# A change to a kernel

A Trainium2 kernel in raw Bass. Each change is traced through the code before it is run; then its result is given, and at the end why.

## The inputs

From the reference program:

~~~python
kernel_name = 'mk_prb_d1_jaxref_r4_11364c'
_drawn_inputs = setup_inputs
def setup_inputs(seed: int=0):
    np.random.seed(seed)
    _w = jnp.asarray
    def _L0_attn_setup():
        import jax, jax.numpy as jnp
        import numpy as np
        DIM = 256
        HEADS = 16
        HEAD_DIM = DIM // HEADS
        B, S = (4, 1024)
        key = jax.random.key(seed)
        ks = jax.random.split(key, 8)
        sc = 1.0 / np.sqrt(DIM)
        return {'x': jax.random.normal(ks[0], (B, S, DIM), dtype=jnp.float32), 'Wq': jax.random.normal(ks[1], (DIM, DIM), dtype=jnp.float32) * sc, 'Wk': jax.random.normal(ks[2], (DIM, DIM), dtype=jnp.float32) * sc, 'Wv': jax.random.normal(ks[3], (DIM, DIM), dtype=jnp.float32) * sc, 'Wp': jax.random.normal(ks[4], (DIM, DIM), dtype=jnp.float32) * sc, 'bp': jnp.zeros((DIM,), dtype=jnp.float32), 'conv_w': jax.random.normal(ks[5], (DIM, 3), dtype=jnp.float32) * (1.0 / np.sqrt(3.0)), 'conv_b': jnp.zeros((DIM,), dtype=jnp.float32)}
    _L0_attn_in = _L0_attn_setup()
    def _L0_ffn_setup():
        import jax, jax.numpy as jnp
        import numpy as np
        DIM = 256
        HIDDEN = 768
        SCALE = 1.0 / 127.0
        def _dequant(w_int, dtype):
            return w_int.astype(dtype) * jnp.asarray(SCALE, dtype)
        key = jax.random.key(seed)
        k_x, k_g, k_u, k_d = jax.random.split(key, 4)
        x = jax.random.normal(k_x, (4, 512, DIM), dtype=jnp.float32)
        w_gate = jax.random.randint(k_g, (HIDDEN, DIM), -127, 128, dtype=jnp.int32)
        w_up = jax.random.randint(k_u, (HIDDEN, DIM), -127, 128, dtype=jnp.int32)
        w_down = jax.random.randint(k_d, (DIM, HIDDEN), -127, 128, dtype=jnp.int32)
        return {'x': x, 'w_gate': w_gate, 'w_up': w_up, 'w_down': w_down}
    _L0_ffn_in = _L0_ffn_setup()
    _d = {'L0_attn_x': _L0_attn_in['x'], 'L0_attn_Wq': _L0_attn_in['Wq'], 'L0_attn_Wk': _L0_attn_in['Wk'], 'L0_attn_Wv': _L0_attn_in['Wv'], 'L0_attn_Wp': _L0_attn_in['Wp'], 'L0_attn_bp': _L0_attn_in['bp'], 'L0_attn_conv_w': _L0_attn_in['conv_w'], 'L0_attn_conv_b': _L0_attn_in['conv_b'], 'L0_ffn_w_gate': _L0_ffn_in['w_gate'], 'L0_ffn_w_up': _L0_ffn_in['w_up'], 'L0_ffn_w_down': _L0_ffn_in['w_down']}
    _x0 = _d['L0_attn_x']
    _d['L0_attn_x'] = jax.random.normal(jax.random.fold_in(jax.random.key(seed), 1), (8, 1024, 256), dtype=_x0.dtype)
    del _x0
    return _d
def setup_inputs(seed=0):
    import zlib
    import numpy as np
    out = dict(_drawn_inputs(seed))
    spreads = {'L0_attn_bp': (0.0, 2.0), 'L0_attn_conv_b': (0.0, 2.0)}
    factors = {'L0_attn_Wq': 64.0,
     'L0_attn_Wk': 64.0,
     'L0_attn_Wv': 64.0,
     'L0_attn_Wp': 8.0,
     'L0_attn_conv_w': 8.0}
    for name, (base, spread) in spreads.items():
        noise = np.random.default_rng([zlib.crc32(name.encode()), seed]).standard_normal(out[name].shape)
        drawn = base * np.exp(spread * noise) if base else spread * noise
        out[name] = jnp.asarray(drawn.astype(out[name].dtype))
    for name, factor in factors.items():
        out[name] = (out[name] * factor).astype(out[name].dtype)
    return out
~~~

## The kernel

This version passes the check below. Parts that the changes do not touch are left out, as marked.

~~~python
from contextlib import ExitStack
import concourse.bass as bass
from concourse import mybir
ALU = mybir.AluOpType
ACT = mybir.ActivationFunctionType
AX = mybir.AxisListType
F32 = mybir.dt.float32
F16 = mybir.dt.float16
I32 = mybir.dt.int32
P = 128
CHUNK = 512
TILES = CHUNK // P
PAIR = 2 * P
BANK = 512
HEADS = 16
EPS = 1e-5
FFN_SCALE = 1.0 / 127.0
EXPONENT = 0x7F800000
EXACT_INT = 2048.0
X_UP = 2.0 ** 10
# ... lines 21 to 27 stand in the diff
Y_SPLIT = (2, 3)
Y_PROJECT = 4
def build(nc, x, wqT, wkT, wvT, wpT, bp, conv_w, conv_b, wgT, wuT, wdT, out):
    NB, S, D = x.shape
    HID = wgT.shape[1]
    KT = D // P
    J = HID // P
    HPB = HEADS // KT
    HD = D // HEADS
    CB = S // CHUNK
# ... lines 38 to 41 left out
    assert CB == 2 and KT == 2 and TILES == 4 and KT * D == BANK and KT * PAIR == BANK
    x_v = x.rearrange("b (c i p) d -> (b c) p i d", c=CB, p=P)
    out_v = out.rearrange("b (c i p) d -> (b c) p i d", c=CB, p=P)
    def at(b, c, per_step, k):
        return b * (CB * per_step) + (c * per_step + k)
    with ExitStack() as ctx:
        def sb(name, shape, dt=F32):
            return ctx.enter_context(nc.sbuf_tensor(name, shape, dt))
        def sem(name):
            return ctx.enter_context(nc.semaphore(name))
        names = ["q", "k", "v", "p"]
        w_raw = {n: sb(f"w{n}_raw", [P, KT, D]) for n in names}
        ffn_raw = {n: sb(f"w{n}_int", [P, HID * D // P], I32) for n in "gud"}
        kv_w = [sb(f"kv_w{h}", [P, KT, 2 * D], F16) for h in "hl"]
        q_w = [sb(f"q_w{h}", [P, KT, D], F16) for h in "hl"]
        p_w = [sb(f"p_w{h}", [P, KT, D], F16) for h in "hl"]
        g_w = [sb(f"g_w{h}", [P, KT, HID], F16) for h in "hl"]
        u_w = [sb(f"u_w{h}", [P, KT, HID], F16) for h in "hl"]
        d_w = [sb(f"d_w{h}", [P, J, D], F16) for h in "hl"]
# ... lines 61 to 64 left out
        bp_sb = sb("bp_sb", [P, D])
        ident = sb("ident", [P, P])
        head_mask = sb("head_mask", [P, P])
        half = sb("half", [P, TILES])
        GROUPS = [["k", "v", "q"], ["g", "u"], ["d", "cw", "cb", "p"]]
# ... lines 70 to 77 stand in the diff
        wide = sb("wide", [P, 3])
        gate_up_wide = sb("gate_up_wide", [P, 1])
        scales = sb("scales", [P, 14])
        def col(of, name):
            return of[:, COL[name]:COL[name] + 1]
        def group(of, g):
            return of[:, COL[GROUPS[g][0]]:COL[GROUPS[g][-1]] + 1]
        (q_down, k_down, q_flip, k_flip, y_up, attn_to_y, y_down, silu_in, h_mul, f_down,
         part_a, part_b, part_c, part_d) = (scales[:, i:i + 1] for i in range(14))
        x_in = sb("x_in", [P, CB, TILES, D])
        bn_raw = sb("bn_raw", [P, CB, TILES, 6])
        ln_tmp = sb("ln_tmp", [P, 5, TILES])
        neg_mean = sb("neg_mean", [P, CB, TILES])
        var_eps = sb("var_eps", [P, CB, TILES])
        rstd = sb("rstd", [P, CB, TILES])
        xn = sb("xn", [P, TILES, D])
        xb = sb("xb", [P, CB, TILES, D])
        xT = sb("xT", [P, CB, KT, CHUNK + 2])
        xn_h = sb("xn_h", [P, TILES, D], F16)
        xn_l = sb("xn_l", [P, TILES, D], F16)
        xh = sb("xh", [P, CB, TILES, KT, P], F16)
        xl = sb("xl", [P, CB, TILES, KT, P], F16)
        k_neg = sb("k_neg", [P, 2, 2, D])
        k_exp = sb("k_exp", [P, 2, 2, D])
        k_relu = sb("k_relu", [P, 2, 2, D])
        tap_part = [t[:, :, :, :].rearrange("p a b d -> p a (b d)") for t in (k_exp, k_relu)]
        k_sb = sb("k_sb", [P, TILES, D])
        v_sb = sb("v_sb", [P, TILES, KT * G, VW])
# ... lines 106 to 114 left out
        attn = sb("attn", [P, TILES, D])
# ... lines 116 to 124 left out
        res = sb("res", [P, CB, TILES, D])
        out_sb = sb("out_sb", [P, CB, TILES, D])
        ps = ctx.enter_context(nc.psum_tensor("ps", [P, 8, BANK], F32))
        def gate_bank(j):
            return 2 * ((j + 1) % 2)
        STATE = 6
        QKV = [4, 6]
        TURNED = [5, 7]
        MAX_BANK = [7, STATE, 7]
        SPREAD_COL = 2 * P
# ... lines 135 to 142 left out
        def halves(bank):
            return ps[:, bank, :].rearrange("p (k n) -> p k n", k=2)
# ... lines 145 to 148 left out
        maxed = [sem(f"group{g}_maxed") for g in range(len(GROUPS))]
        max_turned = [sem(f"group{g}_max_turned") for g in range(len(GROUPS))]
        max_found = [sem(f"group{g}_max_found") for g in range(len(GROUPS))]
        max_spread = [sem(f"group{g}_max_spread") for g in range(len(GROUPS))]
        reduced = [sem(f"group{g}_reduced") for g in range(len(GROUPS))]
        scaled = [sem(f"group{g}_scaled") for g in range(len(GROUPS))]
        small_op = sem("scale_steps")
        k_hi, v_hi, kv_lo, q_hi, q_lo = sem("k_hi"), sem("v_hi"), sem("kv_lo"), sem("q_hi"), sem("q_lo")
        p_hi, p_lo, d_hi, d_lo = sem("p_hi"), sem("p_lo"), sem("d_hi"), sem("d_lo")
        gate_up_hi, gate_up_lo = sem("gate_up_hi"), sem("gate_up_lo")
        gate_up_seen, down_seen = sem("gate_up_wide_seen"), sem("down_wide_seen")
        taps_made = sem("taps_made")
# ... lines 161 to 166 stand in the diff
        bn_squared, bn_var = sem("bn_squared"), sem("bn_var")
        rstd_ready, xn_ready = sem("rstd_ready"), sem("xn_ready")
        bias_in, sums_due, norms_due = sem("bias_loaded"), sem("sums_due"), sem("norms_due")
        xb_filled = [sem(f"xb{c}_filled") for c in range(CB)]
# ... lines 171 to 198 left out
        def _(sp):
            def load_weights(n, w, raw):
                sp.dma_start(raw, w.rearrange("(k p) n -> p k n", p=P)).then_inc(w_in[n], 16)
            def ffn_rows(n, w):
                return ffn_raw[n][:, :].rearrange("p (k n) -> p k n", n=w.shape[1])
            def turn(b, c, pairs, slot):
                for tokens, channels, ready, turned in pairs:
                    sp.wait_ge(ready, at(b, c, 2, 0))
                    sp.sem_inc(turns_due, 1)
# ... lines 208 to 212 left out
            sp.dma_start(x_in[:, 0, 0:2, :], x_v[0][:, 0:2, :]).then_inc(first_x[0], 16)
# ... lines 214 to 216 left out
            sp.dma_start(x_in[:, 1, :, :], x_v[1]).then_inc(x_loaded[1], 16)
# ... lines 218 to 222 left out
            sp.dma_start(bp_sb[:, :], bp.rearrange("(o n) -> o n", o=1).broadcast_to([P, D])).then_inc(bias_in, 16)
            def fill_bias(c):
                sp.dma_start(xb[:, c, :, :],
                             bp_sb[:, :].unsqueeze(1).broadcast_to([P, TILES, D])).then_inc(xb_filled[c], 16)
# ... lines 227 to 232 left out
            def store_pair(b, c, p):
                tiles = slice(2 * p, 2 * p + 2)
                sp.wait_ge(out_ready, at(b, c, 2, p + 1))
                sp.dma_start(out_v[b * CB + c][:, tiles, :], out_sb[:, c, tiles, :]).then_inc(out_stored[c], 16)
            def step(b, c, attend, ahead):
                if not (isinstance(b, int) and b == NB - 1):
# ... lines 239 to 241 left out
                    sp.dma_start(x_in[:, c, :, :], x_v[CB * b + (c + CB)]).then_inc(x_loaded[c], 16)
# ... lines 243 to 257 left out
        def _(pool):
            def add_x(b, c):
                pool.wait_ge(xb_filled[c], b * 16 + 16)
                pool.sem_inc(sums_due, 1)
                pool.dma_start(xb[:, c, :, :], x_v[CB * b + c], accum_op=ALU.add).then_inc(xb_summed[c], 16)
# ... lines 263 to 265 left out
            def layernorm(b, c):
                pool.wait_ge(ln_ready, at(b, c, 1, 1))
                nc.gpsimd.tensor_tensor(rstd[:, c, :], var_eps[:, c, :], half[:, :], ALU.pow).then_inc(rstd_ready, 1)
                pool.wait_ge(rstd_ready, at(b, c, 1, 1))
                if isinstance(b, int) and b == 0:
# ... lines 271 to 273 left out
                pool.sem_inc(norms_due, 1)
                for i in range(TILES):
# ... lines 276 to 278 left out
            def put_xT(b, c):
                pool.wait_ge(xh_turned, at(b, c, 16, 0))
                pool.wait_ge(xl_turned, at(b, c, 16, 0))
                if isinstance(b, int) and b == 0:
# ... lines 283 to 285 left out
                if c == 1:
                    nc.gpsimd.tensor_tensor(xT[:, 0, :, CHUNK + 1:CHUNK + 2], xh[:, 1, 0, :, 0:1],
                                            xl[:, 1, 0, :, 0:1], ALU.add)
                    nc.gpsimd.tensor_tensor(xT[:, 1, :, 0:1], xh[:, 0, TILES - 1, :, P - 1:P],
                                            xl[:, 0, TILES - 1, :, P - 1:P], ALU.add)
                nc.gpsimd.tensor_tensor(xT[:, c, :, 1:1 + CHUNK].rearrange("p k (i t) -> p i k t", i=TILES),
                                        xh[:, c, :, :, :], xl[:, c, :, :, :], ALU.add).then_inc(xT_ready, 1)
            nc.gpsimd.memset(half[:, :], -0.5).then_inc(consts, 1)
            nc.gpsimd.memset(ones[:, :], 1.0).then_inc(consts, 1)
            nc.gpsimd.memset(ident[:, :], 0.0).then_inc(consts, 1)
# ... lines 296 to 300 left out
            nc.gpsimd.affine_select(out=ident[:, :], in_=ident[:, :], compare_op=ALU.not_equal, fill=1.0,
                                    base=0, pattern=[[-1, P]], channel_multiplier=1).then_inc(consts, 1)
            hm = head_mask[:, :].rearrange("p (h e) -> p h e", h=HPB)
            nc.gpsimd.affine_select(out=hm, in_=hm, compare_op=ALU.is_ge, fill=0.0, base=0,
                                    pattern=[[-HD, HPB], [0, HD]], channel_multiplier=1).then_inc(consts, 1)
            pool.wait_ge(consts, 6)
# ... lines 307 to 313 stand in the diff
            pool.wait_ge(first_xh, 1)
            nc.gpsimd.tensor_tensor(xl[:, 0, :, :, :], xT[:, 0, :, 1:1 + CHUNK].rearrange("p k (i t) -> p i k t", i=TILES),
                                    xh[:, 0, :, :, :], ALU.subtract).then_inc(first_xl, 1)
            def first_keys(p):
                pool.wait_ge(k_parts, p + 1)
                nc.gpsimd.tensor_tensor(k_sb[:, 2 * p:2 * p + 2, :], k_exp[:, p, :, :], k_relu[:, p, :, :],
                                        ALU.add).then_inc(k_ready, 1)
            def first_middle_taps():
                pool.wait_ge(taps_made, 2)
                pool.sem_inc(norms_due, 1)
                pool.wait_ge(xT_ready, 1)
                for k in range(KT):
                    nc.gpsimd.tensor_scalar(local[:, k, 0:CHUNK], xT[:, 0, k, 1:1 + CHUNK], cw[:, k, 1:2],
                                            cb[:, k:k + 1], ALU.mult, ALU.add).then_inc(mid_tap, 1)
            pool.wait_ge(gate_up_seen, 1)
            pool.sem_inc(norms_due, 1)
            pool.wait_ge(gate_up_hi, 3)
            first_keys(0)
            def step(b, c, attend, ahead):
                if ahead:
                    nb, ncx = (b, 1) if c == 0 else (b + 1, 0)
                    layernorm(nb, ncx)
                    if isinstance(b, int) and b == 0 and c == 0:
                        first_keys(1)
                        for p in range(2):
                            if p == 1:
                                pool.wait_ge(max_spread[2], 1)
                                pool.sem_inc(norms_due, 1)
                            pool.wait_ge(xn_h_ready, p + 1)
                            tiles = slice(2 * p, 2 * p + 2)
                            nc.gpsimd.tensor_tensor(xn_l[:, tiles, :], xn[:, tiles, :], xn_h[:, tiles, :],
                                                    ALU.subtract).then_inc(xn_l_ready, 1)
                        pool.wait_ge(scaled[2], 1)
                        pool.sem_inc(norms_due, 1)
                        nc.gpsimd.tensor_scalar(d_w[0][:, D_BY_ACT:J, :],
                                                ffn_raw["d"][:, D_BY_ACT * D:J * D].rearrange("p (k n) -> p k n", n=D),
                                                col(scale_up, "d"), None, ALU.mult).then_inc(d_hi, 1)
                        add_x(0, 0)
                    add_x(nb, ncx)
                    if isinstance(b, int) and b == 0 and c == 0:
# ... lines 354 to 358 left out
            for side, done, before in ((0, left_tap, mid_tap), (1, conv_done, left_tap)):
                for k in range(KT):
# ... lines 361 to 363 left out
                    nc.gpsimd.tensor_tensor(here, here, tap_part[side][:, k, :], ALU.add).then_inc(done, 1)
            for p in range(2):
                cols = slice(p * PAIR, (p + 1) * PAIR)
                pool.wait_ge(yh_ready, at(NB - 1, 0, 2, p + 1))
                nc.gpsimd.tensor_tensor(yl[:, :, cols], y[:, :, cols], yh[:, :, cols],
                                        ALU.subtract).then_inc(yl_ready, 1)
        @block.scalar
        def _(act):
            def x_high(b, c, pairs=(0, 1)):
                for p in pairs:
# ... lines 374 to 376 left out
                    tiles = slice(2 * p, 2 * p + 2)
                    nc.scalar.activation(xn_h[:, tiles, :], xn[:, tiles, :], ACT.Copy).then_inc(xn_h_ready, 1)
            act.dma_start(x_in[:, 0, 2:TILES, :], x_v[0][:, 2:TILES, :]).then_inc(first_x[1], 16)
            for n, w in (("k", wkT), ("v", wvT)):
                act.dma_start(w_raw[n][:, :, :], w.rearrange("(k p) n -> p k n", p=P)).then_inc(w_in[n], 16)
            nc.scalar.preload_act_table(ACT.Exp)
            def high(dst, src, name, done):
                g = [name in names for names in GROUPS].index(True)
                act.wait_ge(scaled[g], 1)
                nc.scalar.activation(dst, src, ACT.Copy, scale=col(scale_up, name)).then_inc(done, 1)
# ... lines 387 to 391 left out
            nc.scalar.activation(xh[:, 0, :, :, :], xT[:, 0, :, 1:1 + CHUNK].rearrange("p k (i t) -> p i k t", i=TILES),
                                 ACT.Copy).then_inc(first_xh, 1)
            def middle_tap(b, c, k):
                if k == 0:
                    if isinstance(b, int) and b == 0:
# ... lines 397 to 406 left out
            def y_high(b, c, p):
                cols = slice(p * PAIR, (p + 1) * PAIR)
                act.wait_ge(y_ready, at(b, c, 2, p + 1))
                nc.scalar.activation(yh[:, :, cols], y[:, :, cols], ACT.Copy).then_inc(yh_ready, 1)
            def step(b, c, attend, ahead):
                past = not (isinstance(b, int) and b == 0 and c == 0)
                def key_parts(p):
                    bank = 2 * p
                    act.wait_ge(kv_done, at(b, c, 2, p + 1))
                    if past:
                        act.wait_ge(k_ready, at(b, c - 1, 2, p + 1))
                    nc.scalar.activation(k_neg[:, p, :, :], ps[:, bank:bank + 2, 0:D], ACT.Relu,
                                         scale=k_flip if past else -1.0 / X_UP).then_inc(k_flipped, 1)
                    nc.scalar.activation(k_relu[:, p, :, :], ps[:, bank:bank + 2, 0:D], ACT.Relu,
                                         scale=k_down if past else 1.0 / X_UP)
                    if not past and p == 0:
                        high(q_w[0][:, :, :], w_raw["q"][:, :, :], "q", q_hi)
                    if past:
                        act.wait_ge(acc_done, at(b, c - 1, 2, p + 1))
                    elif p == 0:
                        act.wait_ge(ones_made, 3)
                    for i in range(2):
                        ins = nc.scalar.activation(v_sb[:, 2 * p + i, :, 0:GROUP],
# ... lines 430 to 437 stand in the diff
                def query_parts():
                    act.wait_ge(q_done, at(b, c, 1, 1))
                    if past and not (isinstance(b, int) and b == 0):
                        act.wait_ge(q_ready, at(b, c - 1, 1, 1))
                    bank = 0 if past else FIRST_Q
                    nc.scalar.activation(q_neg[:, :, :], ps[:, bank:bank + 2, :], ACT.Relu,
                                         scale=q_flip).then_inc(q_flipped, 1)
                    act.wait_ge(q_flipped, at(b, c, 1, 1))
                    nc.scalar.activation(q_exp[:, :, :] if past else q_sb[:, 0, :, :], q_neg[:, :, :], ACT.Exp,
                                         scale=-1.0).then_inc(q_parts, 1)
                def silu(j):
                    act.wait_ge(gu_done, at(b, c, J, j + 1))
                    if past or j >= 2:
                        act.wait_ge(hid_ready, at(b, c, J, j - 1))
                    nc.scalar.activation(act_g[:, j % 2, :], ps[:, gate_bank(j), :], ACT.Silu,
                                         scale=silu_in).then_inc(silu_ready, 1)
                def hidden_high(j):
                    act.wait_ge(hid_ready, at(b, c, J, j + 1))
                    if past and j == 0:
                        act.wait_ge(down_done, at(b, c - 1, 2, 2))
                    nc.scalar.activation(hh[:, j, :], hid[:, j % 2, :], ACT.Copy).then_inc(hh_ready, 1)
                if past:
                    if not (isinstance(b, int) and b == 0):
                        act.wait_ge(xT_ready, at(b, c, 1, 0))
# ... lines 462 to 467 stand in the diff
                nc.scalar.preload_act_table(ACT.Silu)
                for j in range(J):
                    silu(j)
                    if past:
                        if j == 2 and not attend:
                            high(p_w[0][:, :, :], w_raw["p"][:, :, :], "p", p_hi)
                        if j >= 1:
                            hidden_high(j - 1)
                    elif j == 0:
                        high(kv_w[0][:, :, D:2 * D], w_raw["v"][:, :, :], "v", v_hi)
# ... lines 478 to 480 left out
                    elif j == 2:
                        x_high(0, 1, (1,))
                        hidden_high(1)
                        high(kv_w[0][:, :, 0:D], w_raw["k"][:, :, :], "k", k_hi)
                    elif j == 4:
                        high(d_w[0][:, 0:D_BY_ACT, :],
                             ffn_raw["d"][:, 0:D_BY_ACT * D].rearrange("p (k n) -> p k n", n=D), "d", d_hi)
# ... lines 488 to 494 left out
                    if past and ahead and j == (X_SPLIT if attend else FIRST_X_SPLIT):
# ... lines 496 to 503 left out
                if ahead:
                    nc.scalar.preload_act_table(ACT.Exp)
                    if not past:
                        query_parts()
                        nc.scalar.activation(first_q_relu, ps[:, FIRST_Q:FIRST_Q + 2, :], ACT.Relu,
# ... lines 509 to 513 left out
            run(act, step)
            act.wait_ge(out_ready, NB * CB * 2 + 1)
            act.dma_start(out_v[NB * CB - 1][:, 3, :], out_sb[:, 1, 3, :]).then_inc(out_stored[1], 16)
        @block.vector
# ... lines 518 to 545 stand in the diff
                    dve.wait_ge(xl_turned, at(b, c, 16, -16))
                tiles = slice(2 * p, 2 * p + 2)
                nc.vector.tensor_tensor(xn_l[:, tiles, :], xn[:, tiles, :], xn_h[:, tiles, :],
                                        ALU.subtract).then_inc(xn_l_ready, 1)
            ops = [0]
            def scale_op(ins):
                ops[0] += 1
                ins.then_inc(small_op, 1)
                dve.wait_ge(small_op, ops[0])
# ... lines 555 to 563 stand in the diff
                pow_, up = group(power, g), group(scale_up, g)
                scale_op(nc.vector.tensor_scalar(group(over_all, g), ps[:, MAX_BANK[g], SPREAD_COL:SPREAD_COL + len(GROUPS[g])], TINY, None,
                                                 ALU.max))
                scale_op(nc.vector.tensor_scalar(pow_.bitcast(I32), group(over_all, g).bitcast(I32), EXPONENT, None,
                                                 ALU.bitwise_and))
                scale_op(nc.vector.reciprocal(up, pow_))
                scale_op(nc.vector.tensor_scalar(up, up, W_UP, None, ALU.mult))
            def maximum(n, src, dims):
                g = [n in names for names in GROUPS].index(True)
                nc.vector.tensor_reduce(col(maxima, n), src, dims, ALU.max,
                                        apply_absolute_value=True).then_inc(maxed[g], 1)
            def weight_maximum(n):
                dve.wait_ge(w_in[n], 16)
                if n in w_raw:
                    maximum(n, w_raw[n][:, :, :], AX.XY)
                else:
                    maximum(n, ffn_raw[n][:, :], AX.X)
            def low(dst, src, name, hi, halved, n, done):
                dve.wait_ge(halved, n)
                nc.vector.scalar_tensor_tensor(out=dst, in0=src, scalar=col(scale_up, name), in1=hi, op0=ALU.mult,
                                               op1=ALU.subtract).then_inc(done, 1)
            def ffn_blocks(n, k):
                return ffn_raw[n][:, :].rearrange("p (k n) -> p k n", k=k)
            def gate_up_high(n, w, src):
                nc.vector.tensor_scalar(w, src, col(scale_up, n), None, ALU.mult).then_inc(gate_up_hi, 1)
            def feature_scales(n, flip, down):
                nc.vector.tensor_scalar(flip, col(power, n), -1.0 / (X_UP * W_UP), None, ALU.mult)
# ... lines 591 to 611 stand in the diff
                nc.vector.tensor_scalar(h_mul, col(scale_up, "g"), H_DOWN / W_UP, None, ALU.mult).then_inc(scaled[1], 1)
                scale_op(nc.vector.tensor_scalar(wide[:, 0:2], group(over_all, 1), EXACT_INT, None, ALU.is_gt))
                nc.vector.tensor_reduce(gate_up_wide[:, :], wide[:, 0:2], AX.X, ALU.max).then_inc(gate_up_seen, 1)
            def gate_up_low_halves():
                dve.wait_ge(gate_up_seen, 1)
                with dve.If(dve.value_load(gate_up_wide[0:1, 0:1].bitcast(I32))):
                    for n, w in (("g", g_w), ("u", u_w)):
                        low(w[1][:, :, :], ffn_blocks(n, KT), n, w[0][:, :, :], gate_up_hi, 3, gate_up_lo)
            def late_maxima():
                weight_maximum("p")
                dve.wait_ge(small_in, 32)
                maximum("cw", cw_raw[:, :, :], AX.XY)
                maximum("cb", cb_raw[:, :], AX.X)
            def down_scales():
                powers(2)
                scale_op(nc.vector.scalar_tensor_tensor(out=part_d, in0=col(power, "g"),
                                                        scalar=FFN_SCALE ** 2 / (H_DOWN * X_UP * W_UP * W_UP),
                                                        in1=col(power, "u"), op0=ALU.mult, op1=ALU.mult))
                nc.vector.tensor_scalar(wide[:, 2:3], col(over_all, "d"), EXACT_INT, None,
                                        ALU.is_gt).then_inc(down_seen, 1)
                nc.vector.tensor_tensor(f_down, part_d, col(power, "d"), ALU.mult).then_inc(scaled[2], 1)
            def down_low_half():
                dve.wait_ge(down_seen, 1)
                with dve.If(dve.value_load(wide[0:1, 2:3].bitcast(I32))):
                    low(d_w[1][:, :, :], ffn_blocks("d", J), "d", d_w[0][:, :, :], d_hi, 2, d_lo)
            def projection_scales():
                nc.vector.scalar_tensor_tensor(out=y_down, in0=col(power, "p"), scalar=2 * W_UP ** -2, in1=part_b,
                                               op0=ALU.mult, op1=ALU.mult)
            def attention_scales():
                scale_op(nc.vector.scalar_tensor_tensor(out=part_b, in0=col(power, "v"), scalar=4.0,
                                                        in1=col(power, "cw"), op0=ALU.mult, op1=ALU.add))
                scale_op(nc.vector.scalar_tensor_tensor(out=part_a, in0=part_b, scalar=64.0,
                                                        in1=col(power, "cb"), op0=ALU.mult, op1=ALU.add))
# ... lines 645 to 647 left out
                scale_op(nc.vector.tensor_scalar(y_up, part_c, W_UP / 2, None, ALU.mult))
                nc.vector.tensor_tensor(cb[:, :], cb_raw[:, :], y_up.broadcast_to([P, KT]), ALU.mult).then_inc(taps_made, 1)
                nc.vector.scalar_tensor_tensor(out=cw[:, :, :], in0=cw_raw[:, :, :], scalar=1.0 / X_UP,
                                               in1=y_up.unsqueeze(2).broadcast_to([P, KT, 3]), op0=ALU.mult,
                                               op1=ALU.mult).then_inc(taps_made, 1)
# ... lines 653 to 656 left out
            def normalise(b, c, p, banks):
# ... lines 658 to 667 left out
                nc.vector.tensor_tensor(
# ... lines 669 to 671 left out
                    ALU.mult).then_inc(attn_ready, 1)
            def put_y(b, c, p, banks):
# ... lines 674 to 680 left out
                nc.vector.scalar_tensor_tensor(out=y[:, :, cols], in0=halves(banks[p]), scalar=attn_to_y,
                                               in1=local[:, :, c * CHUNK + p * PAIR:c * CHUNK + (p + 1) * PAIR],
                                               op0=ALU.mult, op1=ALU.add).then_inc(y_ready, 1)
            def y_low(b, c, p):
                cols = slice(p * PAIR, (p + 1) * PAIR)
                dve.wait_ge(yh_ready, at(b, c, 2, p + 1))
                nc.vector.tensor_tensor(yl[:, :, cols], y[:, :, cols], yh[:, :, cols],
                                        ALU.subtract).then_inc(yl_ready, 1)
            def output(b, c, p, banks):
# ... lines 690 to 693 left out
                nc.vector.scalar_tensor_tensor(out=out_sb[:, c, 2 * p:2 * p + 2, :], in0=halves(banks[p]),
                                               scalar=y_down, in1=res[:, c, 2 * p:2 * p + 2, :],
                                               op0=ALU.mult, op1=ALU.add).then_inc(out_ready, 1)
            def last_output(banks):
# ... lines 698 to 700 left out
                for i in range(2):
                    nc.vector.scalar_tensor_tensor(out=out_sb[:, 1, 2 + i, :], in0=ps[:, banks[1], i * D:(i + 1) * D],
                                                   scalar=y_down, in1=res[:, 1, 2 + i, :],
                                                   op0=ALU.mult, op1=ALU.add).then_inc(out_ready, 1)
            def tap(b, c, k, side):
# ... lines 706 to 708 left out
                nc.vector.scalar_tensor_tensor(out=here, in0=xT[:, c, k, side:side + CHUNK],
                                               scalar=cw[:, k, side:side + 1], in1=here,
                                               op0=ALU.mult, op1=ALU.add).then_inc(done, 1)
            def step(b, c, attend, ahead):
                past = not (isinstance(b, int) and b == 0 and c == 0)
# ... lines 714 to 716 left out
                def put_k(p):
# ... lines 718 to 720 left out
                    nc.vector.tensor_tensor(k_sb[:, 2 * p:2 * p + 2, :], k_exp[:, p, :, :], k_relu[:, p, :, :],
                                            ALU.add).then_inc(k_ready, 1)
# ... lines 723 to 729 left out
                def put_first_q():
                    dve.wait_ge(q_parts, 1)
                    dve.wait_ge(q_read, 1)
                    nc.vector.tensor_tensor(q_sb[:, 0, :, :], q_sb[:, 0, :, :], first_q_relu,
                                            ALU.add).then_inc(q_ready, 1)
                def put_q(b, c):
                    dve.wait_ge(q_parts, at(b, c, 1, 1))
                    dve.wait_ge(q_read, at(b, c, 1, 1))
                    nc.vector.tensor_tensor(q_sb[:, c, :, :], q_exp[:, :, :], q_relu[:, :, :],
                                            ALU.add).then_inc(q_ready, 1)
                def put_state():
                    dve.wait_ge(acc_done, at(b, c, 2, 2))
                    acc = ps[:, STATE, 0:KT * VW].rearrange("p (k n) -> p k n", k=KT)
# ... lines 743 to 745 left out
                    if isinstance(b, int) and b == 0:
                        dve.wait_ge(consts, 7)
                    dve.wait_ge(acc_kept, at(b, c, 1, 0))
                    nc.vector.tensor_tensor(whole_acc[:, :, :], first_acc[:, :, :], acc, ALU.add).then_inc(acc_kept, 1)
                    dve.wait_ge(acc_kept, at(b, c, 1, 1))
                    nc.vector.tensor_tensor(
# ... lines 752 to 754 left out
                        .broadcast_to([P, KT, G, GROUP]), ALU.mult)
                    nc.vector.tensor_tensor(state[:, :, P:AW],
                                            whole_acc[:, :, GROUP:VW].broadcast_to([P, KT, HPB]),
                                            head_mask[:, 0:P:HD].unsqueeze(1).broadcast_to([P, KT, HPB]),
                                            ALU.mult).then_inc(state_ready, 1)
                def hidden(j):
                    dve.wait_ge(silu_ready, at(b, c, J, j + 1))
                    if past or j >= 2:
                        dve.wait_ge(hl_ready, at(b, c, J, j - 1))
                    nc.vector.scalar_tensor_tensor(out=hid[:, j % 2, :], in0=act_g[:, j % 2, :], scalar=h_mul,
                                                   in1=ps[:, gate_bank(j) + 1, :], op0=ALU.mult,
                                                   op1=ALU.mult).then_inc(hid_ready, 1)
                def hidden_low(j):
                    dve.wait_ge(hh_ready, at(b, c, J, j + 1))
                    nc.vector.tensor_tensor(hl[:, j, :], hid[:, j % 2, :], hh[:, j, :],
                                            ALU.subtract).then_inc(hl_ready, 1)
                def put_res(p, banks):
                    dve.wait_ge(down_done, at(b, c, 2, p + 1))
                    dve.wait_ge(xb_summed[c], b * 16 + 16)
                    if attend:
                        dve.wait_ge(out_ready, at(b - 1, c, 2, p + 1))
                    nc.vector.scalar_tensor_tensor(out=res[:, c, 2 * p:2 * p + 2, :], in0=halves(banks[p]),
                                                   scalar=f_down, in1=xb[:, c, 2 * p:2 * p + 2, :],
# ... lines 778 to 783 stand in the diff
                    gate_up_low_halves()
                    hidden(0)
                    weight_maximum("d")
                    hidden(1)
# ... lines 788 to 790 left out
                    across(2)
# ... lines 792 to 803 left out
                    low(kv_w[1][:, :, 0:D], w_raw["k"][:, :, :], "k", kv_w[0][:, :, 0:D], k_hi, 1, kv_lo)
                    low(kv_w[1][:, :, D:2 * D], w_raw["v"][:, :, :], "v", kv_w[0][:, :, D:2 * D], v_hi, 1, kv_lo)
# ... lines 806 to 895 left out
        def _(pe):
            def tiles_of(bank):
                return ps[:, bank, :].rearrange("p (i t) -> p i t", i=TILES)
# ... lines 899 to 906 left out
            def warm(n):
                for _ in range(n):
                    nc.tensor.matmul(ps[:, 3, 0:P], ident[:, :], ident[:, :], start=True, stop=True)
            def turn_maxima(g):
                pe.wait_ge(maxed[g], len(GROUPS[g]))
                if g == 2:
                    pe.wait_ge(scaled[0], 1)
                nc.tensor.transpose(ps[0:len(GROUPS[g]), MAX_BANK[g], 0:P], group(maxima, g),
                                    ident[:, :]).then_inc(max_turned[g], 1)
# ... lines 916 to 922 stand in the diff
                    pe.wait_ge(first_normed, 1)
                else:
                    pe.wait_ge(xn_ready, 2)
                for i in range(2):
                    for k in range(KT):
                        ins = nc.tensor.transpose(ps[:, FIRST_TURNED[p], k * PAIR + i * P:k * PAIR + (i + 1) * P],
                                                  xn[:, 2 * p + i, k * P:(k + 1) * P], ident[:, :])
                ins.then_inc(first_turned, 1)
            def project_first(p, i, n):
                pe.wait_ge(first_xT, p + 1)
                pe.wait_ge(w_in[n], 16)
                t, half = 2 * p + i, "kv".index(n)
                for k in range(KT):
                    ins = nc.tensor.matmul(ps[:, t, half * D:(half + 1) * D], xT[:, 0, k, 1 + t * P:1 + (t + 1) * P],
                                           w_raw[n][:, k, :], start=(k == 0), stop=(k == KT - 1))
                if (i, n) == (1, "v"):
# ... lines 939 to 945 stand in the diff
                    pe.wait_ge(q_ready, at(b, c, 1, 1))
                for i in (2 * p, 2 * p + 1):
                    for k in range(KT):
                        ins = nc.tensor.matmul(ps[:, banks[p] + i % 2, k * AW:(k + 1) * AW], q_sb[:, c, k, i * P:(i + 1) * P],
                                               state[:, k, :], start=True, stop=True)
                ins.then_inc(qkv_done, 1)
            def transpose_attn(b, c, p, banks):
                pe.wait_ge(attn_ready, at(b, c, 2, p + 1))
                for i in range(2):
                    for k in range(KT):
                        ins = nc.tensor.transpose(ps[:, banks[p], k * PAIR + i * P:k * PAIR + (i + 1) * P],
                                                  attn[:, 2 * p + i, k * P:(k + 1) * P], ident[:, :])
                ins.then_inc(yT_done, 1)
            def project_y(b, c, p, banks):
                pe.wait_ge(yl_ready, at(b, c, 2, p + 1))
                for i in range(2):
                    t = slice((2 * p + i) * P, (2 * p + i + 1) * P)
                    ins = three(ps[:, banks[p], i * D:(i + 1) * D], lambda s, k: (yh, yl)[s][:, k, t],
                                lambda m, k: p_w[m][:, k, :])
                ins.then_inc(wp_done, 1)
            def step(b, c, attend, ahead):
                zero = isinstance(b, int) and b == 0
                past = not (zero and c == 0)
# ... lines 969 to 1006 left out
                def project_q():
                    if past:
                        pe.wait_ge(v_ready, at(b, c, 2, 1))
                    else:
                        pe.wait_ge(first_xl, 1)
                        pe.wait_ge(q_hi, 1)
                        pe.wait_ge(q_lo, 1)
# ... lines 1014 to 1018 left out
                def gate_up(j):
# ... lines 1020 to 1032 left out
                    with pe.If(is_wide["gate_up"]):
                        pe.wait_ge(gate_up_lo, 2)
                        for n, w in enumerate((g_w, u_w)):
# ... lines 1036 to 1038 left out
                    for n, w in enumerate((g_w, u_w)):
# ... lines 1040 to 1043 left out
                def down(p, banks):
                    def both(h, w, j, start=False, stop=False):
                        for i in range(2):
                            t = slice((2 * p + i) * P, (2 * p + i + 1) * P)
                            ins = nc.tensor.matmul(ps[:, banks[p], i * D:(i + 1) * D], h[:, j, t], w[:, j, :],
# ... lines 1049 to 1066 left out
                            both(hh, d_w[1], j)
                    for j in range(J - 2, J):
                        ins = low_half(j)
                    ins.then_inc(down_done, 1)
# ... lines 1071 to 1085 stand in the diff
                    is_wide["gate_up"] = pe.value_load(gate_up_wide[0:1, 0:1].bitcast(I32))
                    pe.wait_ge(gate_up_hi, 3)
                    gate_up(0)
                    gate_up(1)
# ... lines 1090 to 1092 left out
                    turn_maxima(2)
                    accumulate(1)
                    spread_maxima(2)
# ... lines 1096 to 1119 left out
                if isinstance(b, int) and b == 1 and c == 0:
# ... lines 1121 to 1134 left out
                else:
                    first, second = 0, 1
# ... lines 1137 to 1181 left out
~~~

## The check

Each version is built for the chip and then run in the instruction-level simulator with its race detector on. The run must end, and the outputs must be finite and agree with the reference within bounds. A version can fail by a data race, a semaphore race, a deadlock, NaN or inf, wrong values, a read of memory that it has not written, or a refusal by the build. The simulator fills memory that was never written with NaN and refuses most reads of bytes that still belong to an earlier tile. The race detector takes semaphore waits and drains, with what follows from them, as order. Queue order serves between TensorE's matmuls and transposes, except in the row-tile case below; on another engine it does not order a compute instruction's write after an earlier compute instruction's read, whatever the distance. It also counts as data races, when nothing orders them, two engines on one PSUM bank and 32-partition quadrant, reads included; two matmuls from different row tiles of one tiling mode into one bank and quadrant; and two Pool instructions in which different Q7 cores both read or both write the same 16 partitions, the cores being counted from each operand's start partition. A wait on an engine's compute instruction covers its earlier compute instructions. Most reads of SBUF or PSUM bytes last written under another tensor's name are refused, padding included.

## Change 1, to the kernel above

~~~diff
--- before.py
+++ after.py
@@ -21,7 +21,7 @@
 W_UP = 2.0 ** 14
 H_DOWN = 2.0 ** -20
 TINY = 2.0 ** -96
-WARM_UP = 18
+WARM_UP = 14
 D_BY_ACT = 4
 X_SPLIT = 4
 FIRST_X_SPLIT = 3
@@ -70,8 +70,8 @@
         COL = {n: i for i, n in enumerate(sum(GROUPS, []))}
         maxima = sb("maxima", [P, len(COL)])
         over_all = sb("over_all", [P, len(COL)])
-        group_max = sb("group_max", [len(COL), 1])
-        spread = sb("spread", [len(COL), len(COL)])
+        group_max = sb("group_max", [len(COL), len(GROUPS)])
+        spread = sb("spread", [len(COL), len(GROUPS), len(COL)])
         ones = sb("ones", [len(COL), P])
         power = sb("power", [P, len(COL)])
         scale_up = sb("scale_up", [P, len(COL)])
@@ -161,6 +161,7 @@
         x_loaded = [sem(f"x_loaded{c}") for c in range(CB)]
         first_x = [sem(f"first_x{p}_loaded") for p in range(2)]
         first_normed, first_turned = sem("first_normed"), sem("first_turned")
+        first_rstd, first_step = sem("first_rstd"), sem("first_step")
         first_xT, first_xh, first_xl = sem("first_xT"), sem("first_xh"), sem("first_xl")
         out_stored = [sem(f"out_stored{c}") for c in range(CB)]
         bn_seen, bn_merged, ln_ready = sem("bn_seen"), sem("bn_merged"), sem("ln_ready")
@@ -307,7 +308,27 @@
             nc.gpsimd.affine_select(out=hm, in_=hm, compare_op=ALU.is_ge, fill=0.0, base=HD - 1,
                                     pattern=[[HD, HPB], [0, HD]], channel_multiplier=-1).then_inc(consts, 1)
             pool.wait_ge(ln_ready, 1)
-            nc.gpsimd.tensor_tensor(rstd[:, 0, :], var_eps[:, 0, :], half[:, :], ALU.pow).then_inc(rstd_ready, 1)
+            nc.gpsimd.tensor_tensor(rstd[:, 0, 0:2], var_eps[:, 0, 0:2], half[:, 0:2], ALU.pow).then_inc(first_rstd, 1)
+            pool.wait_ge(bn_seen, TILES)
+            pool.sem_inc(norms_due, 1)
+            even, odd = bn_raw[:, 0, 2:TILES, 0:3], bn_raw[:, 0, 2:TILES, 3:6]
+            total, apart, spread_, square, var = (ln_tmp[:, n, 2:TILES] for n in range(5))
+            nc.gpsimd.tensor_tensor(apart, even[:, :, 1], odd[:, :, 1], ALU.subtract)
+            nc.gpsimd.tensor_tensor(spread_, even[:, :, 2], odd[:, :, 2], ALU.add)
+            nc.gpsimd.tensor_tensor(total, even[:, :, 1], odd[:, :, 1], ALU.add).then_inc(first_step, 1)
+            pool.wait_ge(first_step, 1)
+            nc.gpsimd.tensor_scalar(neg_mean[:, 0, 2:TILES], total, -0.5, None, ALU.mult)
+            nc.gpsimd.tensor_tensor(square, apart, apart, ALU.mult).then_inc(first_step, 1)
+            pool.wait_ge(first_step, 2)
+            nc.gpsimd.tensor_scalar(square, square, D / 4.0, None, ALU.mult).then_inc(first_step, 1)
+            pool.wait_ge(first_step, 3)
+            nc.gpsimd.tensor_tensor(var, spread_, square, ALU.add).then_inc(first_step, 1)
+            pool.wait_ge(first_step, 4)
+            nc.gpsimd.tensor_scalar(var_eps[:, 0, 2:TILES], var, X_UP ** -2 / D, EPS * X_UP ** -2, ALU.mult,
+                                    ALU.add).then_inc(first_step, 1)
+            pool.wait_ge(first_step, 5)
+            nc.gpsimd.tensor_tensor(rstd[:, 0, 2:TILES], var_eps[:, 0, 2:TILES], half[:, 2:TILES],
+                                    ALU.pow).then_inc(rstd_ready, 1)
             pool.wait_ge(rstd_ready, 1)
             normalise(0, 2).then_inc(xn_ready, 1)
             normalise(0, 3).then_inc(xn_ready, 1)
@@ -430,8 +451,6 @@
                                                    ps[:, bank + i, D:2 * D].rearrange("p (g n) -> p g n", n=GROUP),
                                                    ACT.Copy, scale=1.0 if past else col(scale_up, "v"))
                     ins.then_inc(v_ready, 1)
-                    if not past and p == 1:
-                        high(u_w[0][:, 0, :], ffn_raw["u"][:, 0:HID], "u", gate_up_hi)
                     act.wait_ge(k_flipped, at(b, c, 2, p + 1))
                     nc.scalar.activation(k_exp[:, p, :, :], k_neg[:, p, :, :], ACT.Exp,
                                          scale=-1.0).then_inc(k_parts, 1)
@@ -462,6 +481,8 @@
                         for k in range(KT):
                             middle_tap(*((b, 0) if c == 1 else (b - 1, 1)), k)
                 key_parts(0)
+                if not past:
+                    high(u_w[0][:, 0, :], ffn_raw["u"][:, 0:HID], "u", gate_up_hi)
                 key_parts(1)
                 if past:
                     query_parts()
@@ -518,28 +539,35 @@
         def _(dve):
             def stats(b, c):
                 first = isinstance(b, int) and b == 0 and c == 0
+                tiles = slice(0, 2 if first else TILES)
                 if not first:
                     dve.wait_ge(x_loaded[c], (b + c) * 16)
-                for i in range(TILES):
-                    if first and i % 2 == 0:
-                        dve.wait_ge(first_x[i // 2], 16)
+                    if isinstance(b, int) and b == 0:
+                        dve.wait_ge(rstd_ready, 1)
+                else:
+                    dve.wait_ge(first_x[0], 16)
+                for i in range(tiles.stop):
                     nc.vector.bn_stats(bn_raw[:, c, i, :], x_in[:, c, i, :]).then_inc(bn_seen, 1)
-                even, odd = bn_raw[:, c, :, 0:3], bn_raw[:, c, :, 3:6]
-                total, apart, spread, square, var = (ln_tmp[:, n, :] for n in range(5))
-                dve.wait_ge(bn_seen, at(b, c, TILES, TILES))
+                even, odd = bn_raw[:, c, tiles, 0:3], bn_raw[:, c, tiles, 3:6]
+                total, apart, spread, square, var = (ln_tmp[:, n, tiles] for n in range(5))
+                dve.wait_ge(bn_seen, 2 if first else at(b, c, TILES, TILES))
                 nc.vector.tensor_tensor(apart, even[:, :, 1], odd[:, :, 1], ALU.subtract)
                 nc.vector.tensor_tensor(spread, even[:, :, 2], odd[:, :, 2], ALU.add)
                 nc.vector.tensor_tensor(total, even[:, :, 1], odd[:, :, 1], ALU.add).then_inc(bn_merged, 1)
                 dve.wait_ge(bn_merged, at(b, c, 1, 1))
-                nc.vector.tensor_scalar(neg_mean[:, c, :], total, -0.5, None, ALU.mult)
+                nc.vector.tensor_scalar(neg_mean[:, c, tiles], total, -0.5, None, ALU.mult)
                 nc.vector.scalar_tensor_tensor(out=square, in0=apart, scalar=0.25, in1=apart, op0=ALU.mult,
                                                op1=ALU.mult).then_inc(bn_squared, 1)
                 dve.wait_ge(bn_squared, at(b, c, 1, 1))
                 nc.vector.scalar_tensor_tensor(out=var, in0=spread, scalar=1.0 / D, in1=square, op0=ALU.mult,
                                                op1=ALU.add).then_inc(bn_var, 1)
                 dve.wait_ge(bn_var, at(b, c, 1, 1))
-                nc.vector.tensor_scalar(var_eps[:, c, :], var, EPS, X_UP ** -2,
+                nc.vector.tensor_scalar(var_eps[:, c, tiles], var, EPS, X_UP ** -2,
                                         ALU.add, ALU.mult).then_inc(ln_ready, 1)
+                if first:
+                    dve.wait_ge(first_x[1], 16)
+                    for i in range(2, TILES):
+                        nc.vector.bn_stats(bn_raw[:, 0, i, :], x_in[:, 0, i, :]).then_inc(bn_seen, 1)
             def x_low(b, c, p):
                 dve.wait_ge(xn_h_ready, at(b, c, 2, p - 1))
                 if p == 0:
@@ -555,9 +583,9 @@
             def across(g):
                 n = len(GROUPS[g])
                 dve.wait_ge(max_turned[g], 1)
-                nc.vector.tensor_reduce(group_max[0:n, :], ps[0:n, MAX_BANK[g], 0:P], AX.X, ALU.max).then_inc(max_found[g], 1)
+                nc.vector.tensor_reduce(group_max[0:n, g:g + 1], ps[0:n, MAX_BANK[g], 0:P], AX.X, ALU.max).then_inc(max_found[g], 1)
                 dve.wait_ge(max_found[g], 1)
-                nc.vector.tensor_scalar(spread[0:n, 0:n], ident[0:n, 0:n], group_max[0:n, :], None,
+                nc.vector.tensor_scalar(spread[0:n, g, 0:n], ident[0:n, 0:n], group_max[0:n, g:g + 1], None,
                                         ALU.mult).then_inc(max_spread[g], 1)
             def powers(g):
                 dve.wait_ge(reduced[g], 1)
@@ -591,21 +619,20 @@
                 return nc.vector.tensor_scalar(down, col(power, n), 1.0 / (X_UP * W_UP), None, ALU.mult)
             stats(0, 0)
             weight_maximum("k")
-            dve.wait_ge(rstd_ready, 1)
+            dve.wait_ge(first_rstd, 1)
             for i in range(2):
                 ins = nc.vector.tensor_scalar(xn[:, i, :], x_in[:, 0, i, :], neg_mean[:, 0, i:i + 1],
                                               rstd[:, 0, i:i + 1], ALU.add, ALU.mult)
             ins.then_inc(first_normed, 1)
-            weight_maximum("v")
             weight_maximum("q")
             weight_maximum("g")
+            weight_maximum("v")
+            weight_maximum("u")
             across(0)
-            weight_maximum("u")
+            across(1)
             powers(0)
             feature_scales("q", q_flip, q_down)
             feature_scales("k", k_flip, k_down).then_inc(scaled[0], 1)
-            across(1)
-            low(q_w[1][:, :, :], w_raw["q"][:, :, :], "q", q_w[0][:, :, :], q_hi, 1, q_lo)
             def gate_up_scales():
                 powers(1)
                 nc.vector.tensor_scalar(silu_in, col(power, "g"), FFN_SCALE / (X_UP * W_UP), None, ALU.mult)
@@ -778,6 +805,7 @@
                                                    op0=ALU.mult, op1=ALU.add).then_inc(res_ready, 1)
                 if not past:
                     gate_up_scales()
+                    low(q_w[1][:, :, :], w_raw["q"][:, :, :], "q", q_w[0][:, :, :], q_hi, 1, q_lo)
                     gate_up_high("g", g_w[0][:, :, :], ffn_blocks("g", KT))
                     gate_up_high("u", u_w[0][:, 1, :], ffn_raw["u"][:, HID:2 * HID])
                     stats(nb, ncx)
@@ -916,7 +944,7 @@
             def spread_maxima(g):
                 n = len(GROUPS[g])
                 pe.wait_ge(max_spread[g], 1)
-                nc.tensor.matmul(ps[:, MAX_BANK[g], SPREAD_COL:SPREAD_COL + n], ones[0:n, :], spread[0:n, 0:n], start=True,
+                nc.tensor.matmul(ps[:, MAX_BANK[g], SPREAD_COL:SPREAD_COL + n], ones[0:n, :], spread[0:n, g, 0:n], start=True,
                                  stop=True).then_inc(reduced[g], 1)
             def turn_first(p):
                 if p == 0:
@@ -939,7 +967,6 @@
                     ins.then_inc(kv_done, 1)
             warm(WARM_UP)
             turn_first(0)
-            turn_first(1)
             def query(b, c, p, banks):
                 if p == 0:
                     pe.wait_ge(state_ready, b + 1)
@@ -1071,15 +1098,16 @@
                 if not past:
                     project_first(0, 0, "k")
                     project_first(0, 0, "v")
+                    project_first(0, 1, "k")
+                    turn_first(1)
                     turn_maxima(0)
-                    project_first(0, 1, "k")
                     project_first(0, 1, "v")
+                    turn_maxima(1)
                     spread_maxima(0)
                     project_first(1, 0, "k")
+                    spread_maxima(1)
                     project_first(1, 0, "v")
-                    turn_maxima(1)
                     project_first(1, 1, "k")
-                    spread_maxima(1)
                     project_first(1, 1, "v")
                     project_q()
                     pe.wait_ge(gate_up_seen, 1)
~~~

### Trace

1. Hunks in order.
- `WARM_UP` 18 to 14.
- `group_max` becomes [9, 3] and `spread` [9, 3, 9].
- New semaphores `first_rstd` and `first_step`.
- Pool: `rstd` of chunk 0 is made in two halves. Pool computes the statistics of tiles 2 and 3 itself, with one extra `norms_due` increment.
- ACT: the high half of `u_w[0][:, 0, :]` moves from inside `key_parts(1)` to between the two `key_parts`.
- DVE `stats`: the first call covers tiles 0:2, then runs `bn_stats` on tiles 2 and 3. The (0,1) call gains a wait on `rstd_ready`.
- DVE `across`: indexed by g.
- DVE prologue: waits `first_rstd`. Maxima run q, g, v, u, then `across(0)`, `across(1)`, `powers(0)`. The `low` of q moves into the step, after `gate_up_scales`.
- PE: `spread[0:n, g, 0:n]`; `turn_first(1)` and the `turn_maxima`/`spread_maxima` calls move.

2. `WARM_UP`: bank 3 gets 14 identity products instead of 18, each with `start=True`. The bank is rewritten by `project_first(1, 1, ...)`. Nothing counts these matmuls, and PE order covers the overwrite.

3. Is each row of the first statistics written before Pool reads it? DVE waits `first_x[0]`, issues two `bn_stats` (`bn_seen` = 2), waits 2 and merges 0:2. The `var_eps` write raises `ln_ready` to 1. DVE then waits `first_x[1]` and issues two more, so `bn_seen` = 4. Pool waits `ln_ready` 1 and makes `rstd[:, 0, 0:2]` from columns 0:2 only. It then waits `bn_seen, TILES` = 4 and reads `bn_raw[:, 0, 2:4, ...]`. All four increments come from DVE alone, so 4 has one meaning. The next call waits `at(0,1,4,4)` = 8, which is 4 + 4.

4. Pool's chain: does each result have a wait before use? `apart`, `spread_` and `total` end in `first_step` 1, which is waited. `neg_mean` and `square` end in 2; the in-place product ends in 3; `var` in 4; `var_eps` in 5; then pow increments `rstd_ready`. A wait on one instruction covers the earlier ones, so `spread_` and `neg_mean` are ordered too. Every operand starts at partition 0, so each Q7 core stays on its own 16 partitions. All operands are SBUF, which GpSimd may touch; the Trainium skill's PSUM page forbids it only PSUM.

5. Arithmetic: the old form is (spread/D + apart²/4 + EPS)·X_UP⁻². The new one is (spread + apart²·D/4)·X_UP⁻²/D + EPS·X_UP⁻². Expanding gives the same value. `neg_mean` is -0.5·total in both. The scale 2⁻²⁸ is well inside fp32.

6. Does `normalise(0, 2)` on Pool see loaded `x_in`? Its tiles 2 and 3 arrive under `first_x[1]`; DVE waited for that before the `bn_stats` that raise `bn_seen` to 4, and Pool waited for 4. The order follows transitively.

7. DVE replaced `rstd_ready` by `first_rstd`. It reads `rstd[:, 0, 0:2]`, which that increment covers, and its own `neg_mean[:, 0, 0:2]`, ordered through `ln_ready` and then Pool. What of `ln_tmp[:, n, 2:4]`, shared with Pool and rewritten in full by `stats(0, 1)`? That call has `b == 0` and not `first`, so it executes `dve.wait_ge(rstd_ready, 1)`. That increment is Pool's last reader of the chain. The lost wait is thus restored where it matters, and later calls follow it.

8. Counts: `ln_ready` is 1 after the first chunk and 2 after (0,1). `rstd_ready` likewise gets one increment from the first chunk, since the first half uses `first_rstd`. `layernorm` expects `at(0,1,1,1)` = 2, which holds. `norms_due` gets one more increment. No printed line waits on it, and its increments sit irregularly between waits; any waiter would be in left-out lines.

9. Maxima and shared scratch: could `across(1)` overwrite what PE still reads for group 0? `across(0)` writes `group_max` column 0 and `spread[:, 0]`; `across(1)` uses column and plane 1. The bytes differ. Group 0 has n = 3, group 1 n = 2, group 2 n = 4; each reads exactly `[0:n, g, 0:n]`, which it wrote. `ident` supplies n rows. Growth is a hundred bytes or so per partition.

10. PSUM of the maxima: `turn_maxima(0)` writes bank 7, `turn_maxima(1)` bank 6. While DVE reads bank 7 in `across(0)`, PE goes to banks 1 and 6, then waits `max_spread[0]` before writing bank 7. The bank 6 read in `across(1)` is separated likewise by `max_spread[1]`. `powers(0)` reads bank 7 after `reduced[0]`; `turn_maxima(2)` waits `scaled[0]`. `powers(1)` reads bank 6 after `reduced[1]`, and PE waits `gate_up_seen` before the later work. `project_q` comes earlier, but it needs `q_lo`, now issued after `powers(1)`, so that is stricter than before.

11. `turn_maxima(1)` now precedes the `first_xT` 2 wait of `project_first(1, 0, "k")`. It writes bank 6; does `FIRST_TURNED[1]` lie there, still being read? Its definition is left out. Bank 7 is excluded by the old order, where `turn_maxima(0)` followed with only `first_xT` 1 waited. Bank 6 is not excluded by a printed line, so this stays a residual uncertainty.

12. Deadlock trace. PE: `turn_first(0)` needs `first_normed`; `project_first(0, 0)` needs `first_xT` 1; `turn_first(1)` needs `xn_ready` 2, which needs only DVE's `bn_seen` 4. `turn_maxima(0)` needs maxima k, q, v; `turn_maxima(1)` needs g, u. DVE finishes all of these before its first wait on PE, in `across(0)`. DVE then gets `max_turned[0]`, `max_turned[1]` and `reduced[0]`. PE's `spread_maxima(0)` comes after `turn_maxima(1)` and needs only `across(0)`. No cycle.

13. ACT against DVE: `key_parts(0)` needs `kv_done` 1, raised by `(i, n) == (1, "v")`, which still comes last in the pair. Inside it, `high` of q needs `scaled[0]`, set in the DVE prologue. Then `u_w` waits `scaled[1]`, set in `gate_up_scales`, which needs `reduced[1]`. PE issues that matmul before `project_first(1, 0, "v")`. DVE's `low` of q then waits `q_hi`, already issued by ACT before its wait on `scaled[1]`. PE's `project_q` gets `q_lo`. `gate_up_hi` still totals 3 (ACT one, DVE two), and every printed waiter asks for all 3.

14. Accumulation: in bank 1, k columns 0:256 finish their two-step group before v starts in 256:512. `turn_first(1)` falls between finished groups. The Trainium skill says `first_mm` clears bits, not data, so k survives.

15. Weighing: no printed line yields a race, cycle or wrong value. The riskiest access is DVE's full rewrite of `ln_tmp` in `stats(0, 1)` beside Pool's use of columns 2:4, closed by `dve.wait_ge(rstd_ready, 1)`. The unseen bank of `FIRST_TURNED[1]` is the main residue. The forecast is a pass.

Verdict before the run: it passes the check (chance of passing: 82 in 100).

### Result

The version passed the check. It also gave the right result on a Trainium2 chip.

## Why change 1 passed

A near version failed with a data race:

~~~text
RaceCondition: Single-core race (core 0)
WRITE(group_max) without proper synchronization with prior op READ(group_max) which is DVE instruction #20, but this WRITE is only synchronized with DVE instructions through #19.
Prior Instruction I-1136 : DVE TensorScalarPtr wait:S[group0_max_found]>=1 out=[dt.float32@spread_set:[[9, 3], [1, 3]]] in=[dt.float32@ident_set:[[128, 3], [1, 3]], dt.float32@group_max_set:[[1, 3], [1, 1]]] op0=AluOpType.mult reverse0=False op1=AluOpType.bypass reverse1=False apply_transpose=False is_tensor_scalar_addr=False is_scalar_tensor_tensor=False is_tensor_tensor_scan=False negate_second_output=False  update:S[group0_max_spread]++1
[cut]
~~~

From that version to this one:

~~~diff
--- before.py
+++ after.py
@@ -71,6 +71,6 @@
         maxima = sb("maxima", [P, len(COL)])
         over_all = sb("over_all", [P, len(COL)])
-        group_max = sb("group_max", [len(COL), 1])
-        spread = sb("spread", [len(COL), len(COL)])
+        group_max = sb("group_max", [len(COL), len(GROUPS)])
+        spread = sb("spread", [len(COL), len(GROUPS), len(COL)])
         ones = sb("ones", [len(COL), P])
         power = sb("power", [P, len(COL)])
@@ -584,7 +584,7 @@
                 n = len(GROUPS[g])
                 dve.wait_ge(max_turned[g], 1)
-                nc.vector.tensor_reduce(group_max[0:n, :], ps[0:n, MAX_BANK[g], 0:P], AX.X, ALU.max).then_inc(max_found[g], 1)
+                nc.vector.tensor_reduce(group_max[0:n, g:g + 1], ps[0:n, MAX_BANK[g], 0:P], AX.X, ALU.max).then_inc(max_found[g], 1)
                 dve.wait_ge(max_found[g], 1)
-                nc.vector.tensor_scalar(spread[0:n, 0:n], ident[0:n, 0:n], group_max[0:n, :], None,
+                nc.vector.tensor_scalar(spread[0:n, g, 0:n], ident[0:n, 0:n], group_max[0:n, g:g + 1], None,
                                         ALU.mult).then_inc(max_spread[g], 1)
             def powers(g):
@@ -945,5 +945,5 @@
                 n = len(GROUPS[g])
                 pe.wait_ge(max_spread[g], 1)
-                nc.tensor.matmul(ps[:, MAX_BANK[g], SPREAD_COL:SPREAD_COL + n], ones[0:n, :], spread[0:n, 0:n], start=True,
+                nc.tensor.matmul(ps[:, MAX_BANK[g], SPREAD_COL:SPREAD_COL + n], ones[0:n, :], spread[0:n, g, 0:n], start=True,
                                  stop=True).then_inc(reduced[g], 1)
             def turn_first(p):
~~~

The riskiest place is DVE's prologue, which now runs `across(0)` and `across(1)` back to back. Both once used one `group_max` column and one `spread` block. In the passing kernel `powers(0)` stood between them: its wait on `reduced[0]` follows PE's wait on `max_spread[0]`, so both the `tensor_scalar` read of `group_max` and PE's read of `spread` were over.

Now `across(1)` waits only `max_turned[1]` before it writes `group_max`, and PE issues `turn_maxima(1)` before `spread_maxima(0)`. That wait therefore covers neither reader.

The near version's message shows this. Prior instruction I-1136 reads `group_max`, writes `spread` and updates `group0_max_spread`; the later write is ordered only through DVE #19, while the read is #20. The writer is likely the `tensor_reduce` of `across(1)`. By the check's stated rule, queue order off TensorE does not order a compute instruction's write after an earlier compute instruction's read.

`group_max[0:n, g:g + 1]` and `spread[0:n, g, 0:n]` keep this version right: the groups touch different bytes, and PE reads the same plane g. The same reuse of `spread` against PE's matmul would likely be the near version's next race; not run.

The trace in hindsight. Step 9 decided it: separate columns and planes per group. It asked only about PE's read; the message names DVE's own read of `group_max`, which the same separation closes. Step 15 ranked `ln_tmp` as the riskiest access, while the near run failed at `group_max`.

Step 11 rested on the left-out definition of `FIRST_TURNED`, and step 8 on unseen waiters of `norms_due`; the simulator pass settles both for the check. The separate chip result was right as well.

To carry over. When a reorder brings two calls of a helper with shared scratch together, check which wait between them covered the first call's readers, including reads on the same non-TensorE engine. If that wait has moved, see whether each call has its own bytes.
